# A change to a kernel

A Trainium2 kernel in Tile for eight cores. Each change is traced through the code before it is run; then its result is given, and at the end why.

## The inputs

From the reference program:

~~~python
kernel_name = 'mk_sandwich_d1_jaxref_r4_922294'
~~~

The reference program's inputs, by name, type and shape, before any split over the cores:

~~~text
L0_attn_x: bfloat16 [4, 2048, 256]
L0_attn_w_q: bfloat16 [256, 256]
L0_attn_w_k: bfloat16 [256, 256]
L0_attn_w_v: bfloat16 [256, 256]
L0_attn_w_o: bfloat16 [256, 256]
L0_attn_b_o: bfloat16 [256]
L0_ffn_gate_w: bfloat16 [8, 256]
L0_ffn_gate_b: bfloat16 [8]
L0_ffn_w1: bfloat16 [8, 512, 256]
L0_ffn_b1: bfloat16 [8, 512]
L0_ffn_w3: bfloat16 [8, 512, 256]
L0_ffn_b3: bfloat16 [8, 512]
L0_ffn_w2: bfloat16 [8, 256, 256]
L0_ffn_b2: bfloat16 [8, 256]
L0_ffn_sw1: bfloat16 [512, 256]
L0_ffn_sb1: bfloat16 [512]
L0_ffn_sw3: bfloat16 [512, 256]
L0_ffn_sb3: bfloat16 [512]
L0_ffn_sw2: bfloat16 [256, 256]
L0_ffn_sb2: bfloat16 [256]
~~~

## The kernel

This version passes the check below.

~~~python
from collections import deque
import numpy as np
import concourse.bass as bass
import concourse.tile as tile
from concourse import mybir
from concourse.kernels.custom_comms.mesh import tile_mesh_allgather_device
F32 = mybir.dt.float32
BF = mybir.dt.bfloat16
I32 = mybir.dt.int32
AF = mybir.ActivationFunctionType
OP = mybir.AluOpType
AX = mybir.AxisListType
D = 256
S = 2048
NQ = 1024
NE = 8
BIG = 3.0e38
ALL = [list(range(8))]
def input_shard_spec():
    e = ("core_a", "core_b", "hbm")
    return {
        "L0_attn_x": (("core_a", "core_b"), None, None),
        "L0_ffn_w1": (e, None, None),
        "L0_ffn_w3": (e, None, None),
        "L0_ffn_w2": (e, None, None),
        "L0_ffn_sw1": (e, None),
        "L0_ffn_sw3": (e, None),
        "L0_ffn_sw2": (e, None),
        "L0_ffn_b1": (e, None),
        "L0_ffn_b3": (e, None),
        "L0_ffn_sb1": (e,),
        "L0_ffn_sb3": (e,),
    }
def _key_tok(kt, c):
    p = np.arange(128)
    i = 64 * kt + (p % 64)
    return 2 * i + np.where(p < 64, c, 1 - c)
def _masks():
    m = np.zeros((2, 128, 192), np.float32)
    for c in range(2):
        k = _key_tok(2, c)[:, None]
        t = 2 * (128 + np.arange(64))[None, :] + c
        m[c, :, 0:64] = np.where(k <= t, BIG, 0.0)
        k = _key_tok(1, c)[:, None]
        t = 2 * np.arange(128)[None, :] + c
        m[c, :, 64:192] = np.where((k <= t) | ((k < 196) & (t < 196)), BIG, 0.0)
    return m
def _consts():
    c = np.zeros((128, 133), np.float32)
    c[:, 0:128] = np.eye(128)
    for j in range(4):
        c[32 * j + 16, 129 + j] = 1.0
        c[32 * j + 16, 128] = 1.0
    return c
def kernel(tc, ins, outs):
    nc = tc.nc
    nc_v, nc_s, nc_t, nc_g = nc.vector, nc.scalar, nc.tensor, nc.gpsimd
    x_in = ins["L0_attn_x"]
    out = outs[0]
    pid = nc.partition_id()
    par = pid % 2
    opar = 1 - par
    mask_d = nc.inline_tensor(_masks(), name="mask_c")
    const_d = nc.inline_tensor(_consts(), name="const_c")
    with tc.sbuf_pool(name="w", bufs=1) as wp, tc.sbuf_pool(name="mo", bufs=2) as mp, \
            tc.psum_pool(name="sc", bufs=2) as scp, tc.psum_pool(name="hp", bufs=2) as hp, \
            tc.psum_pool(name="yp", bufs=1) as yp, tc.psum_pool(name="vp", bufs=1) as vp:
        ppc = tc.sbuf_pool(name="pp", bufs=8)
        ppool = ppc.__enter__()
        tmpc = tc.sbuf_pool(name="tmp", bufs=1)
        tp = tmpc.__enter__()
        xv = x_in[0].rearrange("(k i two) d -> two i k d", i=64, two=2)
        def load_x(a):
            xk = mp.tile([128, 4, D], BF, name="xk")
            nc.sync.dma_start(xk[0:64], xv[bass.ds(par, 1), :, a:a + 4, :].rearrange("o i k d -> (o i) k d"))
            nc.sync.dma_start(xk[64:128], xv[bass.ds(opar, 1), :, a:a + 4, :].rearrange("o i k d -> (o i) k d"))
            return xk
        cst = wp.tile([128, 133], BF, name="cst")
        nc_g.dma_start(cst[:], const_d[:, :])
        xks = [load_x(0)]
        wn = tp.tile([128, 4, 2, D], BF, name="wn")
        for n, k in ((1, "w_k"), (0, "w_q"), (2, "w_v"), (3, "w_o")):
            nc.scalar.dma_start(wn[:, n], ins["L0_attn_" + k].rearrange("(a p) d -> p a d", p=128))
        en = tp.tile([128, 2, 4, D], BF, name="en")
        bcol = tp.tile([128, 2, 4, 1], BF, name="bcol")
        e2 = tp.tile([128, 2, D], BF, name="e2")
        sn = tp.tile([32, 2, 2, D], BF, name="sn")
        scol = tp.tile([32, 2, 2, 1], BF, name="scol")
        s2 = tp.tile([32, D], BF, name="s2")
        for n in range(2):
            k = ("1", "3")[n]
            ev_ = ins["L0_ffn_w" + k][0].rearrange("(a p two) d -> p two a d", p=128, two=2)
            nc.sync.dma_start(en[:, n].rearrange("p (q a) d -> p q a d", q=2), ev_)
        for n in range(2):
            k = ("1", "3")[n]
            bv_ = ins["L0_ffn_b" + k][0].rearrange("(a p two) -> p two a", p=128, two=2)
            nc.sync.dma_start(bcol[:, n].rearrange("p (q a) o -> p q a o", q=2), bv_[:, :, :, None])
            nc.sync.dma_start(sn[:, n], ins["L0_ffn_sw" + k].rearrange("(p two) d -> p two d", two=2))
            nc.sync.dma_start(scol[:, n], ins["L0_ffn_sb" + k].rearrange("(p two) -> p two", two=2)[:, :, None])
        nc.sync.dma_start(e2[:], ins["L0_ffn_w2"][0].rearrange("(a p) f -> p a f", p=128))
        nc.sync.dma_start(s2[:], ins["L0_ffn_sw2"][:, :])
        xks.append(load_x(4))
        xo = wp.tile([128, 8, D], BF, name="xo")
        xq = x_in[0].rearrange("(k i two) d -> two i k d", i=128, two=2)
        nc.sync.dma_start(xo[:], xq[bass.ds(par, 1)].rearrange("o i k d -> (o i) k d"))
        kone = wp.tile([128, 1], F32, name="kone")
        nc_v.tensor_copy(kone[:], cst[:, 128:129])
        msk = wp.tile([128, 192], BF, name="msk")
        nc_g.dma_start(msk[:], mask_d[bass.ds(par, 1), :, :].rearrange("o p f -> (o p) f"))
        ident = cst[:, 0:128]
        sel4 = cst[:, 129:133]
        gn = wp.tile([8, D], BF, name="gn")
        nc_g.dma_start(gn[:], ins["L0_ffn_gate_w"][:, :])
        gb = wp.tile([128, 8], F32, name="gb")
        nc_g.dma_start(gb[:], ins["L0_ffn_gate_b"][None, :].to_broadcast([128, 8]))
        b2n = wp.tile([9, D], BF, name="b2n")
        nc_g.dma_start(b2n[0:8], ins["L0_ffn_b2"][:, :])
        nc_g.dma_start(b2n[8:9], ins["L0_ffn_sb2"][None, :])
        def hb(shape, dt, name):
            return hp.tile(shape, dt, name=name, tag="h")
        def big(shape, dt, name):
            return scp.tile(shape, dt, name=name, tag="sc")
        ev = [0]
        def evac(o, i, bias=None):
            ev[0] += 1
            if ev[0] % 2 == 0:
                if bias is None:
                    nc_s.copy(o, i)
                else:
                    nc_s.activation(o, i, AF.Identity, bias=bias)
            else:
                if bias is None:
                    nc_v.tensor_copy(o, i)
                else:
                    nc_v.tensor_scalar(o, i, bias, None, OP.add)
        def rstd(v, n, tagp):
            y = mp.tile([128, n], F32, name=tagp + "y")
            ve = mp.tile([128, n], F32, name=tagp + "ve")
            t = mp.tile([128, n], F32, name=tagp + "t")
            nc_v.tensor_scalar(ve[:], v, 1e-5, None, OP.add)
            nc_v.tensor_scalar(y[:].bitcast(I32), ve[:].bitcast(I32), -0.5, 1597463007.0, OP.mult, OP.add)
            for _ in range(2):
                nc_v.scalar_tensor_tensor(t[:], y[:], -0.5, y[:], OP.mult, OP.mult)
                nc_v.tensor_tensor(t[:], t[:], ve[:], OP.mult)
                nc_v.scalar_tensor_tensor(y[:], t[:], 1.5, y[:], OP.add, OP.mult)
            return y
        def stats(srcs, tagp):
            n = len(srcs)
            bs = mp.tile([128, n, 6], F32, name=tagp + "bs")
            mv = mp.tile([128, n, 2], F32, name=tagp + "mv")
            for i, s_ in enumerate(srcs):
                nc_v.bn_stats(bs[:, i, :], s_)
                nc_v.bn_aggr(mv[:, i, :], bs[:, i, :])
            return mv, rstd(mv[:, :, 1], n, tagp)
        wqk = wp.tile([128, 2, 2, 512], BF, name="wqk")
        nc_g.memset(wqk[:], 0.0)
        wv = wp.tile([128, 2, D], BF, name="wv")
        wo = wp.tile([128, 4, D], BF, name="wo")
        won = tp.tile([128, 2, 16, 32], BF, name="won")
        nc_g.memset(won[:], 0.0)
        KT = wp.tile([128, 4, S], BF, name="KT")
        QT = wp.tile([128, 4, NQ], BF, name="QT")
        V = wp.tile([128, 16, 16, 32], BF, name="V")
        nc_g.memset(V[:, :, :, 16:32], 0.0)
        nc_g.memset(V[:, :, :, 16:17], 1.0)
        def prep_attn():
            for n in (1, 0, 2):
                ps = big([128, 2, 2, 128], BF, "wtp")
                for dk in range(2):
                    for a in range(2):
                        nc_t.transpose(ps[:, dk, a, :], wn[:, n, a, 128 * dk:128 * dk + 128], ident)
                if n < 2:
                    for dk in range(2):
                        evac(wqk[:, n, dk].rearrange("p (h m) -> p h m", m=32)[:, :, 0:16],
                             ps[:, dk].rearrange("p a (h m) -> p (a h) m", m=16))
                else:
                    evac(wv[:].rearrange("p a f -> p (a f)"), ps[:].rearrange("p k a f -> p (k a f)"))
        def prep_wo():
            nc_v.tensor_copy(won[:, :, :, 0:16], wn[:, 3].rearrange("p a (h m) -> p a h m", m=16))
            for b in range(2):
                ps = hb([128, 2, 2, 128], BF, "wtp2")
                for g in range(2):
                    for a in range(2):
                        nc_t.transpose(ps[:, g, a, :], won[:, a].rearrange("p h m -> p (h m)")[:, 128 * (2 * b + g):128 * (2 * b + g) + 128], ident)
                evac(wo[:, 2 * b:2 * b + 2].rearrange("p g o -> p (g o)"), ps[:].rearrange("p g a o -> p (g a o)"))
            nc.sync.dma_start(wo[16:17, 0, :], ins["L0_attn_b_o"][None, :])
        def stage(a):
            ps_ = big if a == 0 else hb
            if len(xks) <= a:
                xks.append(load_x(4 * a))
            xk = xks[a]
            mv, rs = stats([xk[:, i, :] for i in range(4)], "l1")
            yield
            xl = mp.tile([128, 4, D], BF, name="xl")
            for i in range(4):
                eng = nc_v if a == 0 or i % 2 else nc_g
                eng.tensor_scalar(xl[:, i], xk[:, i], mv[:, i, 0:1], rs[:, i:i + 1], OP.subtract, OP.mult)
            yield
            xT = mp.tile([128, 2, 512], BF, name="xT")
            ps = ps_([128, 2, 4, 128], BF, "xtp")
            for i in range(4):
                for dk in range(2):
                    nc_t.transpose(ps[:, dk, i, :], xl[:, i, 128 * dk:128 * dk + 128], ident)
            for dk in range(2):
                evac(xT[:, dk], ps[:, dk].rearrange("p u f -> p (u f)"))
            yield
            c0 = 512 * a
            xq_ = [xT[:, dk].rearrange("p (k f) -> p k f", f=128)[:, :, 0:64] for dk in range(2)]
            for g in range(4):
                ps = ps_([128, 512], F32, "kps")
                for dk in range(2):
                    nc_t.matmul(ps[:], wqk[:, 1, dk, 128 * g:128 * g + 128], xT[:, dk], start=dk == 0, stop=dk == 1)
                evac(KT[:, g, c0:c0 + 512], ps[:], kone[:, 0:1])
                if g % 2:
                    yield
            for g in range(0, 4, 2):
                ps = ps_([128, 2, 256], F32, "qps")
                for w in range(2):
                    for dk in range(2):
                        nc_t.matmul(ps[:, w], wqk[:, 0, dk, 128 * (g + w):128 * (g + w) + 128], xq_[dk], start=dk == 0, stop=dk == 1)
                evac(QT[:, g:g + 2, 256 * a:256 * a + 256], ps[:])
            yield
            for u in range(0, 4, 2):
                ps = ps_([128, 2, D], F32, "vps")
                for w in range(2):
                    for dk in range(2):
                        nc_t.matmul(ps[:, w], xT[:, dk, 128 * (u + w):128 * (u + w) + 128], wv[:, dk], start=dk == 0, stop=dk == 1)
                evac(V[:, 4 * a + u:4 * a + u + 2, :, 0:16], ps[:].rearrange("p w (h m) -> p w h m", m=16))
            yield
        WC = 2880
        mine = tp.tile([128, WC], BF, name="mine")
        wall = wp.tile([128, 8, WC], BF, name="wall")
        wsh = wp.tile([128, 2, 2, 2, 256], BF, name="wsh")
        gT = wp.tile([128, 2, 8], BF, name="gT")
        def prep_experts():
            ec0 = tp.tile([128, 2, 4], F32, name="ec0")
            nc_v.tensor_copy(ec0[:], en[:, :, :, 0])
            for n in range(2):
                for t in range(4):
                    nc_v.tensor_scalar(en[:, n, t], en[:, n, t], ec0[:, n, t:t + 1], None, OP.subtract)
            nc_v.tensor_copy(en[:, :, :, 0:1], bcol[:])
            sc0 = tp.tile([32, 2, 2], F32, name="sc0")
            nc_v.tensor_copy(sc0[:], sn[:, :, :, 0])
            for n in range(2):
                for q in range(2):
                    nc_v.tensor_scalar(sn[:, n, q], sn[:, n, q], sc0[:, n, q:q + 1], None, OP.subtract)
            nc_v.tensor_copy(sn[:, :, :, 0:1], scol[:])
            yield
            for n in range(2):
                for dk in range(2):
                    ps = hb([128, 4, 128], BF, "etp")
                    for t in range(4):
                        nc_t.transpose(ps[:, t], en[:, n, t, 128 * dk:128 * dk + 128], ident)
                    evac(mine[:, 1024 * n + 512 * dk:1024 * n + 512 * dk + 512], ps[:].rearrange("p t f -> p (t f)"))
            ps = hb([128, 2, 2, 128], BF, "etp2")
            for fk in range(2):
                for a in range(2):
                    nc_t.transpose(ps[:, fk, a], e2[:, a, 128 * fk:128 * fk + 128], ident)
            evac(mine[:, 2048:2560], ps[:].rearrange("p k a f -> p (k a f)"))
            ps = hb([128, 320], BF, "etp3")
            for n in range(2):
                for dk in range(2):
                    for q in range(2):
                        o_ = 128 * n + 64 * dk + 32 * q
                        nc_t.transpose(ps[:, o_:o_ + 32], sn[:, n, q, 128 * dk:128 * dk + 128], ident[0:32, 0:32])
            for fk in range(2):
                nc_t.transpose(ps[:, 256 + 32 * fk:256 + 32 * fk + 32], s2[:, 128 * fk:128 * fk + 128], ident[0:32, 0:32])
            evac(mine[:, 2560:2880], ps[:])
            yield
            tile_mesh_allgather_device(tc, wall[:], mine[:], "R p f -> S p R f", replica_groups=ALL)
        def prep_rest():
            ps = hb([128, 2, 8], BF, "gtp")
            for dk in range(2):
                nc_t.transpose(ps[:, dk], gn[:, 128 * dk:128 * dk + 128], ident[0:8, 0:8])
            nc_v.tensor_copy(gT[:], ps[:])
            for n in range(2):
                for dk in range(2):
                    for q in range(2):
                        o_ = 2560 + 128 * n + 64 * dk + 32 * q
                        nc_g.tensor_copy(wsh[:, n, dk, q].rearrange("p (r f) -> p r f", f=32), wall[:, :, o_:o_ + 32])
        def w13(e, n, dk, par_, half):
            if e < 8:
                o_ = 1024 * n + 512 * dk + 256 * par_ + 128 * half
                return wall[:, e, o_:o_ + 128]
            return wsh[:, n, dk, par_, 128 * half:128 * half + 128]
        def w2(e, fk):
            if e < 8:
                return wall[:, e, 2048 + 256 * fk:2048 + 256 * fk + 256]
            return wall[:, :, 2816 + 32 * fk:2816 + 32 * fk + 32]
        cw_d = nc.dram_tensor("cw_d", [4, 8, 256], BF)
        def post(c, ctx):
            q0, nq, T = 256 * c, 256, 2
            tail = c == 3
            at = hb([128, T, D], F32, "at")
            for t in range(T):
                for hg in range(4):
                    nc_t.matmul(at[:, t], ctx[hg][:, 128 * t:128 * t + 128], wo[:, hg], start=hg == 0, stop=hg == 3)
            mv, rs = stats([at[:, t] for t in range(T)], "l2")
            x1 = mp.tile([128, T, D], F32, name="x1")
            for t in range(T):
                nc_v.tensor_scalar(x1[:, t], at[:, t], mv[:, t, 0:1], rs[:, t:t + 1], OP.subtract, OP.mult)
            yield
            nc_v.tensor_tensor(x1[:], x1[:], xo[:, q0 // 128:q0 // 128 + T], OP.add)
            yield
            mv, rs = stats([x1[:, t] for t in range(T)], "l3")
            xt = mp.tile([128, T, D], BF, name="xt")
            for t in range(T):
                nc_v.tensor_scalar(xt[:, t], x1[:, t], mv[:, t, 0:1], rs[:, t:t + 1], OP.subtract, OP.mult)
            yield
            xtT = mp.tile([128, 2, nq], BF, name="xtT")
            ps = hb([128, 2, T, 128], BF, "xtps")
            for t in range(T):
                for dk in range(2):
                    nc_t.transpose(ps[:, dk, t], xt[:, t, 128 * dk:128 * dk + 128], ident)
            nc_v.tensor_copy(xtT[:].rearrange("p k f -> p (k f)"), ps[:].rearrange("p k t f -> p (k t f)"))
            yield
            lg = hb([128, T, 8], F32, "lg")
            for t in range(T):
                for dk in range(2):
                    nc_t.matmul(lg[:, t], xtT[:, dk, 128 * t:128 * t + 128], gT[:, dk], start=dk == 0, stop=dk == 1)
            nc_g.memset(xtT[0:1, 0, :], 1.0)
            mx = mp.tile([128, T, 1], F32, name="mx")
            pr = mp.tile([128, T, 8], F32, name="pr")
            bi = mp.tile([128, T, 8], F32, name="bi")
            m8 = mp.tile([128, T, 8], F32, name="m8")
            su = mp.tile([128, T, 1], F32, name="su")
            cwb = mp.tile([128, T, 9], BF, name="cwb")
            nc_g.memset(cwb[:, :, 8:9], 1.0)
            nc_v.tensor_reduce(out=mx[:, :, 0], in_=lg[:], axis=AX.X, op=OP.max)
            nc_v.tensor_tensor(pr[:], lg[:], mx[:].to_broadcast([128, T, 8]), OP.subtract)
            nc_s.activation(pr[:], pr[:], AF.Exp)
            nc_v.tensor_reduce(out=su[:, :, 0], in_=pr[:], axis=AX.X, op=OP.add)
            nc_v.reciprocal(su[:], su[:])
            nc_v.tensor_tensor(pr[:], pr[:], su[:].to_broadcast([128, T, 8]), OP.mult)
            nc_v.tensor_tensor(bi[:], pr[:], gb[:, None, :].to_broadcast([128, T, 8]), OP.add)
            for t in range(T):
                nc_v.max(m8[:, t], bi[:, t])
            nc_v.tensor_tensor(bi[:], bi[:], m8[:, :, 1:2].to_broadcast([128, T, 8]), OP.is_ge)
            nc_v.tensor_tensor(cwb[:, :, 0:8], bi[:], pr[:], OP.mult)
            yield
            cwT = mp.tile([9, nq], BF, name="cwT")
            ps = hb([9, T, 128], BF, "cwt")
            for t in range(T):
                nc_t.transpose(ps[:, t], cwb[:, t], ident)
            nc_v.tensor_copy(cwT[:], ps[:].rearrange("p t f -> p (t f)"))
            cwB = mp.tile([128, 8, nq], BF, name="cwB")
            cwH = mp.tile([8, nq], BF, name="cwH")
            nc_v.tensor_scalar(cwH[:], cwT[0:8, :], 0.5, None, OP.mult)
            nc.sync.dma_start(cw_d[c], cwH[:])
            nc.sync.dma_start(cwB[:], cw_d[c:c + 1].to_broadcast([128, 8, nq]))
            yield
            moeq.append(moe(c, x1, xtT, cwT, cwB))
        def moe(c, x1, xtT, cwT, cwB):
            q0, nq, T = 256 * c, 256, 2
            tail = c == 3
            y = yp.tile([128, T, D], F32, name="y", tag="y")
            for t in range(T):
                nc_t.matmul(y[:, t], cwT[:, 128 * t:128 * t + 128], b2n[:], start=t == 0, stop=False)
            def down(e, a_, last):
                for t in range(T):
                    for fk in range(2):
                        nc_t.matmul(y[:, t], a_[:, fk, 128 * t:128 * t + 128], w2(e, fk), start=False, stop=last and fk == 1 and t == 1)
            P_ = {}
            def front(n, e, half):
                if half == 0:
                    P_[e] = mp.tile([128, 2, 2, nq], BF, name="pe", bufs=3)
                if tail and n % 3:
                    hh = big([128, 2, 2, nq], F32, "hh")
                    h3, h1 = hh[:, 0], hh[:, 1]
                else:
                    h3, h1 = hb([128, 2, nq], F32, "h3")[:], hb([128, 2, nq], F32, "h1")[:]
                for q in range(2):
                    for dk in range(2):
                        nc_t.matmul(h3[:, q], w13(e, 1, dk, q, half), xtT[:, dk], start=dk == 0, stop=dk == 1)
                for q in range(2):
                    for dk in range(2):
                        nc_t.matmul(h1[:, q], w13(e, 0, dk, q, half), xtT[:, dk], start=dk == 0, stop=dk == 1)
                hs = mp.tile([128, 2, nq], BF, name="hs", bufs=3)
                nc_s.copy(hs[:], h3)
                nc_v.tensor_tensor(P_[e][:, :, half], h1, hs[:], OP.mult)
            def mid(e):
                pe = P_[e]
                nc_v.tensor_scalar(pe[:], pe[:], 7.0, None, OP.min)
                nc_v.tensor_scalar(pe[:, 1], pe[:, 1], -7.0, 1.0, OP.max, OP.add)
                nc_g.tensor_tensor(pe[:, 1], pe[:, 0], pe[:, 1], OP.mult)
            def gate(e):
                th = mp.tile([128, 2, nq], BF, name="th", bufs=3)
                nc_s.activation(th[:], P_[e][:, 0], AF.Tanh, scale=0.851)
                if e < 8 and tail:
                    nc_v.scalar_tensor_tensor(th[:], th[:], 1.0, cwB[:, e:e + 1, :].to_broadcast([128, 2, nq]), OP.add, OP.mult)
                else:
                    nc_v.tensor_scalar(th[:], th[:], 1.0, 0.5 if e == 8 else None, OP.add, OP.mult if e == 8 else OP.bypass)
                    if e < 8:
                        nc_g.tensor_tensor(th[:], th[:], cwB[:, e:e + 1, :].to_broadcast([128, 2, nq]), OP.mult)
                return th
            def act(e, th):
                aa = mp.tile([128, 2, nq], BF, name="aa", bufs=3)
                nc_v.tensor_tensor(aa[:], th[:], P_[e][:, 1], OP.mult)
                return aa
            order = (8, 0, 1, 2, 3, 4, 5, 6, 7)
            th = None
            dq = []
            for n, e in enumerate(order):
                p = order[n - 1] if n else None
                front(2 * n, e, 0)
                if n:
                    th = gate(p)
                if dq:
                    down(*dq.pop(0), False)
                yield
                if n:
                    dq.append((p, act(p, th)))
                front(2 * n + 1, e, 1)
                mid(e)
                yield
            th = gate(7)
            down(*dq.pop(0), False)
            if not tail:
                yield
            aa = act(7, th)
            if not tail:
                yield
            down(7, aa, True)
            mv, rs = stats([y[:, t] for t in range(T)], "l4")
            ln = mp.tile([128, T, D], F32, name="ln")
            for t in range(T):
                nc_v.tensor_scalar(ln[:, t], y[:, t], mv[:, t, 0:1], rs[:, t:t + 1], OP.subtract, OP.mult)
            ot = mp.tile([128, T, D], BF, name="ot")
            (nc_v if tail else nc_g).tensor_tensor(ot[:], ln[:], x1[:], OP.add)
            rx = rxp.tile([128, 8, T, D], BF, name="rx")
            tile_mesh_allgather_device(tc, rx[:], ot[:], "R p t f -> S p R t f", replica_groups=ALL)
            for b in range(4):
                for z in range(2):
                    ov = out[b].rearrange("(k p two) d -> two p k d", p=128, two=2)[z]
                    nc.sync.dma_start(ov[:, T * c:T * c + T], rx[:, 2 * b + z])
            yield
        slots = []
        for c in range(4):
            c0 = len(slots)
            if c == 0:
                slots.append((c, None, [(hg, 2, 128, 128, 128 * hg) for hg in range(4)]))
                slots.append((c, None, [(hg, 3, 192, 64, 64 * hg) for hg in range(4)]))
            for hg in range(4):
                for k in range(2 * c):
                    slots.append((c, hg, [(hg, 2 * k, 0, 256, 0), (hg, 2 * k + 1, 0, 256, 256)]))
                if c == 0:
                    slots.append((c, hg, [(hg, 0, 0, 256, 0), (hg, 1, 0, 256, 256)]))
                else:
                    slots.append((c, hg, [(hg, 4 * c, 0, 256, 256), (hg, 4 * c + 3, 192, 64, 0), (hg, 4 * c + 1, 64, 192, 64)]))
            if c > 0:
                slots.insert(c0 + 2, (c, None, [(hg, 4 * c + 2, 128, 128, 128 * hg) for hg in range(4)]))
        def mtt(ap, m):
            nc_v.tensor_tensor(ap, ap, m, OP.min)
        def mask(P, c, hg, blocks):
            if hg is None:
                w_ = blocks[0][3]
                for b in range(2):
                    v = P[:, b, 0:4 * w_].rearrange("p (g f) -> p g f", f=w_)[:, :, 0:64]
                    mtt(v, msk[:, None, 0:64].to_broadcast([128, 4, 64]))
            elif c == 0:
                mtt(P[:, :, 256:384], msk[:, None, 64:192].to_broadcast([128, 2, 128]))
            elif blocks[0][1] == 4 * c:
                mtt(P[:, :, 256:320], msk[:, None, 0:64].to_broadcast([128, 2, 64]))
                mtt(P[:, 0, 0:128].rearrange("p (g f) -> p g f", f=64), msk[:, None, 0:64].to_broadcast([128, 2, 64]))
                mtt(P[:, 1, 0:128].rearrange("p (g f) -> p g f", f=64), msk[:, None, 0:64].to_broadcast([128, 2, 64]))
        pvt = [None]
        ctxs = {}
        edge = {}
        def pv(c, hg, blocks, Ps):
            todo = [(b_, Ps) for b_ in blocks]
            first = blocks[0][1] == 0
            last = c == 0 or blocks[0][1] == 4 * c
            if first:
                pvt[0] = vp.tile([128, 256], F32, name="pv", tag="pv")
            if last:
                todo += [(b_, P_) for b_, P_ in edge[c] if b_[0] == hg]
            t = pvt[0]
            for n, ((_, kt, lo, w_, off), P_) in enumerate(todo):
                for j in range(4):
                    nc_t.matmul(t[32 * j:32 * j + 32, lo:256], V[:, kt, 4 * hg + j, :], P_[j // 2][:, j % 2, off:off + w_],
                                start=kt == 0, stop=last and n == len(todo) - 1)
            if last:
                cs = mp.tile([128, 256], BF, name="cs", bufs=3)
                nc_v.tensor_copy(cs[:], t[:])
                late.append((c, hg, cs))
        late, late2 = [], []
        def norm():
            while late2:
                c, hg, cs, rx_ = late2.pop(0)
                sb = hb([128, 256], F32, "sb")
                for t in range(2):
                    nc_t.matmul(sb[:, 128 * t:128 * t + 128], rx_[:, t], ident, start=True, stop=True)
                cn = mp.tile([128, 256], BF, name=f"cn{hg}")
                nc_v.tensor_tensor(cn[:], cs[:], sb[:], OP.mult)
                ctxs.setdefault(c, []).append(cn)
                if hg == 3:
                    postq.append(post(c, ctxs[c]))
            while late:
                c, hg, cs = late.pop(0)
                st_ = hb([128, 2, 4], F32, "st")
                for t in range(2):
                    nc_t.matmul(st_[:, t], cs[:, 128 * t:128 * t + 128], sel4, start=True, stop=True)
                rt = mp.tile([128, 2, 4, 1], F32, name="rt")
                nc_v.reciprocal(rt[:, :, :, 0], st_[:])
                rx_ = mp.tile([128, 2, 128], BF, name="rx_")
                nc_g.tensor_copy(rx_[:].rearrange("p t (j m) -> p t j m", m=32), rt[:].to_broadcast([128, 2, 4, 32]))
                late2.append((c, hg, cs, rx_))
        postq, moeq, stq = deque(), deque(), deque()
        def step(q, n=1):
            while n > 0 and q:
                if next(q[0], StopIteration) is StopIteration:
                    q.popleft()
                else:
                    n -= 1
            return n
        prep_attn()
        for _ in stage(0):
            pass
        for _ in prep_experts():
            pass
        prep_wo()
        tmpc.__exit__(None, None, None)
        rxc = tc.sbuf_pool(name="rx", bufs=2, reuse_waits="tile")
        rxp = rxc.__enter__()
        man = tc.manual_schedule(engines={mybir.EngineType.PE, mybir.EngineType.DVE, mybir.EngineType.Activation})
        man.__enter__()
        pend = []
        cur = -1
        stages = [stage(1), stage(2), stage(3)]
        stq.extend(stages)
        for i, (c, hg, blocks) in enumerate(slots):
            if c != cur:
                cur = c
                if c > 0:
                    while stq and stages[c - 1] in stq:
                        step(stq)
                if c == 1:
                    prep_rest()
            Ps = []
            wid = sum(b_[3] for b_ in blocks)
            for h2 in range(2):
                sc = big([128, 2, 512], F32, "sc")
                P = ppool.tile([128, 2, 512], BF, name="P" if hg is not None else "PL", bufs=8 if hg is not None else 4)
                Ps.append(P)
                for g, kt, lo, w_, off in blocks:
                    for b in range(2):
                        j = 2 * h2 + b
                        nc_t.matmul(sc[:, b, off:off + w_], KT[32 * j:32 * j + 32, g, 128 * kt:128 * kt + 128],
                                    QT[32 * j:32 * j + 32, g, 256 * c + lo:256 * c + 256], start=True, stop=True)
                nc_s.activation(P[:, :, 0:wid], sc[:, :, 0:wid], AF.Exp, scale=0.25)
            norm()
            if len(pend) >= 2:
                pv(*pend.pop(0))
            for P in Ps:
                mask(P, c, hg, blocks)
            if hg is None:
                edge.setdefault(c, []).extend((b_, Ps) for b_ in blocks)
            else:
                pend.append((c, hg, blocks, Ps))
            if moeq:
                step(moeq, 1 + (c == 1 or i % 3 == 0))
                if i % 3 == 0:
                    step(stq)
            else:
                step(stq, 2 if i % 2 == 0 or c == 0 else 1)
            if i % 2 == 0:
                step(postq)
        for p_ in pend:
            norm()
            pv(*p_)
        norm()
        norm()
        step(moeq, 1000)
        step(postq, 1000)
        step(moeq, 1000)
        man.__exit__(None, None, None)
        rxc.__exit__(None, None, None)
        ppc.__exit__(None, None, None)
~~~

## The check

Each version is built for the chip and then run in the instruction-level simulator with its race detector on. The run must end, and the outputs must be finite and agree with the reference within bounds. A version can fail by a data race, a semaphore race, a deadlock, NaN or inf, wrong values, a read of memory that it has not written, or a refusal by the build. The simulator fills memory that was never written with NaN and refuses most reads of bytes that still belong to an earlier tile. Tile gives a tile its slot at its first write; tiles of one tag take their slots in the order in which the code first writes them, while other ready work may be reordered; a deadlock over slots is found when the kernel is built. The race detector takes semaphore waits and drains, with what follows from them, as order. Queue order serves between TensorE's matmuls and transposes, except in the row-tile case below; on another engine it does not order a compute instruction's write after an earlier compute instruction's read, whatever the distance. It also counts as data races, when nothing orders them, two engines on one PSUM bank and 32-partition quadrant, reads included; two matmuls from different row tiles of one tiling mode into one bank and quadrant; and two Pool instructions in which different Q7 cores both read or both write the same 16 partitions, the cores being counted from each operand's start partition. A wait on an engine's compute instruction covers its earlier compute instructions. Most reads of SBUF or PSUM bytes last written under another tensor's name are refused, padding included.

## Change 1, to the kernel above

~~~diff
--- before.py
+++ after.py
@@ -190,7 +190,6 @@
                 xks.append(load_x(4 * a))
             xk = xks[a]
             mv, rs = stats([xk[:, i, :] for i in range(4)], "l1")
-            yield
             xl = mp.tile([128, 4, D], BF, name="xl")
             for i in range(4):
                 eng = nc_v if a == 0 or i % 2 else nc_g
@@ -237,13 +236,13 @@
             nc_v.tensor_copy(ec0[:], en[:, :, :, 0])
             for n in range(2):
                 for t in range(4):
-                    nc_v.tensor_scalar(en[:, n, t], en[:, n, t], ec0[:, n, t:t + 1], None, OP.subtract)
+                    nc_g.tensor_scalar(en[:, n, t], en[:, n, t], ec0[:, n, t:t + 1], None, OP.subtract)
             nc_v.tensor_copy(en[:, :, :, 0:1], bcol[:])
             sc0 = tp.tile([32, 2, 2], F32, name="sc0")
             nc_v.tensor_copy(sc0[:], sn[:, :, :, 0])
             for n in range(2):
                 for q in range(2):
-                    nc_v.tensor_scalar(sn[:, n, q], sn[:, n, q], sc0[:, n, q:q + 1], None, OP.subtract)
+                    nc_g.tensor_scalar(sn[:, n, q], sn[:, n, q], sc0[:, n, q:q + 1], None, OP.subtract)
             nc_v.tensor_copy(sn[:, :, :, 0:1], scol[:])
             yield
             for n in range(2):
@@ -422,10 +421,10 @@
                 yield
             down(7, aa, True)
             mv, rs = stats([y[:, t] for t in range(T)], "l4")
-            ln = mp.tile([128, T, D], F32, name="ln")
+            ln = mp.tile([128, T, D], F32, name="ln", bufs=1)
             for t in range(T):
                 nc_v.tensor_scalar(ln[:, t], y[:, t], mv[:, t, 0:1], rs[:, t:t + 1], OP.subtract, OP.mult)
-            ot = mp.tile([128, T, D], BF, name="ot")
+            ot = mp.tile([128, T, D], BF, name="ot", bufs=1)
             (nc_v if tail else nc_g).tensor_tensor(ot[:], ln[:], x1[:], OP.add)
             rx = rxp.tile([128, 8, T, D], BF, name="rx")
             tile_mesh_allgather_device(tc, rx[:], ot[:], "R p t f -> S p R t f", replica_groups=ALL)
@@ -480,31 +479,40 @@
                     nc_t.matmul(t[32 * j:32 * j + 32, lo:256], V[:, kt, 4 * hg + j, :], P_[j // 2][:, j % 2, off:off + w_],
                                 start=kt == 0, stop=last and n == len(todo) - 1)
             if last:
-                cs = mp.tile([128, 256], BF, name="cs", bufs=3)
+                cs = mp.tile([128, 256], BF, name="cs", bufs=6)
                 nc_v.tensor_copy(cs[:], t[:])
-                late.append((c, hg, cs))
-        late, late2 = [], []
-        def norm():
-            while late2:
-                c, hg, cs, rx_ = late2.pop(0)
-                sb = hb([128, 256], F32, "sb")
+                late.setdefault(c, []).append(cs)
+                if hg == 3:
+                    postq.append(after(c, late[c] if c < 3 else late[c][3:]))
+                elif c == 3 and hg == 2:
+                    postq.append(norm(c, late[c][0:3], 2))
+        def norm(c, css, pairs):
+            n = len(css)
+            st_ = hb([128, 4, 2, 4], F32, "st")
+            for k, cs in enumerate(css):
                 for t in range(2):
-                    nc_t.matmul(sb[:, 128 * t:128 * t + 128], rx_[:, t], ident, start=True, stop=True)
-                cn = mp.tile([128, 256], BF, name=f"cn{hg}")
-                nc_v.tensor_tensor(cn[:], cs[:], sb[:], OP.mult)
-                ctxs.setdefault(c, []).append(cn)
-                if hg == 3:
-                    postq.append(post(c, ctxs[c]))
-            while late:
-                c, hg, cs = late.pop(0)
-                st_ = hb([128, 2, 4], F32, "st")
-                for t in range(2):
-                    nc_t.matmul(st_[:, t], cs[:, 128 * t:128 * t + 128], sel4, start=True, stop=True)
-                rt = mp.tile([128, 2, 4, 1], F32, name="rt")
-                nc_v.reciprocal(rt[:, :, :, 0], st_[:])
-                rx_ = mp.tile([128, 2, 128], BF, name="rx_")
-                nc_g.tensor_copy(rx_[:].rearrange("p t (j m) -> p t j m", m=32), rt[:].to_broadcast([128, 2, 4, 32]))
-                late2.append((c, hg, cs, rx_))
+                    nc_t.matmul(st_[:, k, t], cs[:, 128 * t:128 * t + 128], sel4, start=True, stop=True)
+            rt = mp.tile([128, 4, 2, 4, 1], F32, name="rt")
+            nc_v.reciprocal(rt[:, 0:n, :, :, 0], st_[:, 0:n])
+            rx_ = mp.tile([128, 4, 2, 128], BF, name="rx_", bufs=1)
+            (nc_g if n > 1 else nc_v).tensor_copy(rx_[:, 0:n].rearrange("p k t (j m) -> p (k t j) m", m=32),
+                                                  rt[:, 0:n].rearrange("p k t j o -> p (k t j) o").to_broadcast([128, 8 * n, 32]))
+            yield
+            for k0 in range(0, n, 2):
+                m = min(2, n - k0)
+                sb = hb([128, 2, 256], F32, "sb")
+                for k in range(m):
+                    for t in range(2):
+                        nc_t.matmul(sb[:, k, 128 * t:128 * t + 128], rx_[:, k0 + k, t], ident, start=True, stop=True)
+                for k in range(m):
+                    cn = mp.tile([128, 256], BF, name=f"cn{len(ctxs.setdefault(c, []))}")
+                    nc_v.tensor_tensor(cn[:], css[k0 + k][:], sb[:, k], OP.mult)
+                    ctxs[c].append(cn)
+                yield
+        def after(c, css):
+            yield from norm(c, css, 2)
+            yield from post(c, ctxs[c])
+        late = {}
         postq, moeq, stq = deque(), deque(), deque()
         def step(q, n=1):
             while n > 0 and q:
@@ -516,6 +524,9 @@
         prep_attn()
         for _ in stage(0):
             pass
+        stages = [stage(1), stage(2), stage(3)]
+        stq.extend(stages)
+        step(stq)
         for _ in prep_experts():
             pass
         prep_wo()
@@ -526,8 +537,6 @@
         man.__enter__()
         pend = []
         cur = -1
-        stages = [stage(1), stage(2), stage(3)]
-        stq.extend(stages)
         for i, (c, hg, blocks) in enumerate(slots):
             if c != cur:
                 cur = c
@@ -548,7 +557,6 @@
                         nc_t.matmul(sc[:, b, off:off + w_], KT[32 * j:32 * j + 32, g, 128 * kt:128 * kt + 128],
                                     QT[32 * j:32 * j + 32, g, 256 * c + lo:256 * c + 256], start=True, stop=True)
                 nc_s.activation(P[:, :, 0:wid], sc[:, :, 0:wid], AF.Exp, scale=0.25)
-            norm()
             if len(pend) >= 2:
                 pv(*pend.pop(0))
             for P in Ps:
@@ -557,21 +565,23 @@
                 edge.setdefault(c, []).extend((b_, Ps) for b_ in blocks)
             else:
                 pend.append((c, hg, blocks, Ps))
+            if postq and (i % 2 or not moeq or c == 1):
+                step(postq)
+                if c < 2:
+                    step(stq)
+            elif moeq and not (c == 2 and stq and i % 3 == 0):
+                step(moeq)
+            else:
+                step(stq, 2 if c == 0 else 1)
+        for p_ in pend:
+            pv(*p_)
+            step(postq)
+            step(moeq)
+        while postq:
+            step(moeq)
+            step(postq)
             if moeq:
-                step(moeq, 1 + (c == 1 or i % 3 == 0))
-                if i % 3 == 0:
-                    step(stq)
-            else:
-                step(stq, 2 if i % 2 == 0 or c == 0 else 1)
-            if i % 2 == 0:
-                step(postq)
-        for p_ in pend:
-            norm()
-            pv(*p_)
-        norm()
-        norm()
-        step(moeq, 1000)
-        step(postq, 1000)
+                step(moeq)
         step(moeq, 1000)
         man.__exit__(None, None, None)
         rxc.__exit__(None, None, None)
~~~

### Trace

1. The diff, in order.
   - `stage`: the first `yield` goes, leaving six: xl, xT, two in the K loop, Q and V.
   - `prep_experts`: the subtractions on `en` (eight) and `sn` (four) move from VectorE to Pool.
   - `moe`: `ln` and `ot` drop to `bufs=1`.
   - `pv`: `cs` goes to `bufs=6`, `late` becomes a dict, and generators are queued on `postq`.
   - `norm` becomes a generator over up to four `cs` tiles. It uses `st` [128,4,2,4], `rt`, `rx_` with `bufs=1`, `sb` [128,2,256] and `cn0`..`cn3`. `after` chains `norm` and `post`.
   - `stages` is built earlier, and one step runs before `prep_experts`.
   - The main loop makes one choice per slot among `postq`, `moeq` and `stq`, except that while c < 2 the `postq` branch also steps `stq`; the tail loop is new.

2. Pool subtractions. `nc_g.tensor_scalar(en[:, n, t], ..., ec0[:, n, t:t + 1], ...)` has SBUF operands only, starting at partition 0, so each Q7 core keeps its own 16 partitions. `ec0` is written by `nc_v.tensor_copy(ec0[:], ...)` first, and the later `nc_v.tensor_copy(en[:, :, :, 0:1], bcol[:])` is a tracked write after it. Tile supplies these cross-engine waits. This closes, for `sn` too.

3. Shapes in `norm`. `rx_[:, 0:n]` has strides k 256, t 128, j 32, so `(k t j)` merges evenly. `rt` merges with strides 8, 4, 1 into 8n entries, matching `[128, 8 * n, 32]`. `st_` is 128 bytes and `sb` is 2*256*4 = 2048 bytes, one bank each. Every matmul there is a single group with `start=True`; the Trainium skill on PSUM says such a start clears bits and not data, so the neighbouring columns survive. For n = 3 the second trip has m = 1 and touches `sb[:, 0]` only. For c = 3 the queue holds `norm` of three tiles before `after` of the fourth, and `step` only advances `q[0]`, so `ctxs[3]` has four entries before `post` reads it.

4. Space in `mp`, per partition. `cs` adds 3*512 = 1536; `rx_` goes from 2*512 to 2048, adding 1024; `rt` adds about 192; `ln` saves 2048 and `ot` saves 1024. The raw sum falls by about 320 bytes, so space does not grow materially.

5. Slot numbering. c = 0 has two edge slots and four others: i = 0..5. c = 1 has 12+1: i = 6..18. c = 2 has 20+1: i = 19..39. c = 3 has 28+1: i = 40..68. `pv` lags: slots 2..5 are consumed at i = 4..7. The edge slot at i = 8 shortens `pend`, after which the lag is again two. The hg 3 ends for c = 0, 1, 2 are slots 5, 18, 39, consumed at i = 7, 20, 41. `after(0)`, `after(1)`, `after(2)` are queued there.

6. Does `stq` take turns from the experts? Stage 1 has one yield done before the loop. With two steps per slot at c = 0: i = 0 and 1 take yields 2..5; i = 2 takes stage 1's sixth and stage 2's first; i = 3 and 4 take 2..5; i = 5 takes stage 2's sixth and stage 3's first. i = 6..10 finish stage 3, and it is popped at i = 11. From c = 2 on `stq` is empty, so its branch costs `moeq` nothing, and K, Q and V are ready early.

7. Are the `cs` slots enough? `after(0)` runs every slot of c = 1: part one at 7, pairs at 8 and 9. `cs` tiles 0..3 are free by 9. Tile 6 is first written at i = 17 and needs tile 0, which closes. Tiles 4..7 are read at 23 and 25; tile 10 is written at i = 36. This closes too.

8. `post(0)` yields six times, at i = 10..15, and appends `moe(0)` at i = 16. `x1` of c = 0 is first written at i = 10.

9. Pace of `moe(0)`. Its loop has nine trips of two yields, 18. Then come two non-tail yields, and on step 21 `ln`, `ot` and the allgather. Steps 1, 2, 3 fall at i = 17, 18, 19. At i = 20 `after(1)` is waiting, and i is even, so step 4 runs. From there odd slots go to `postq` and even ones to `moeq`: i = 22, 24, ..., 38 give steps 5..13. `after(1)` takes 21, 23, 25 for `norm`, 27 for the second `x1`, and 29..37 for the rest; at 39 it ends and queues `moe(1)`. i = 40 gives step 14.

10. `after(2)` arrives at i = 41 and takes 41, 43, 45 for `norm`. Even slots 42, 44, 46 give `moe(0)` steps 15, 16, 17. At i = 47 `post(2)` runs, with `at = hb(...)`, its matmuls, and
    `nc_v.tensor_scalar(x1[:, t], at[:, t], ...)`.
    This is the third `x1`. The tag is the name `x1` in `mp`, which has `bufs=2`. The slots hold c = 0 and c = 1.

11. Question: is the `x1` of c = 0 released by then? Its last reader is `(nc_v if tail else nc_g).tensor_tensor(ot[:], ln[:], x1[:], OP.add)`, in step 21. At i = 47 only 17 steps are done, four short. The third `x1` write therefore waits on an `ot` that comes later in the code.

12. Question: can a reordering escape? `man` lists PE, DVE and Activation, whose name suggests that their code order is kept; then `ln` on VectorE follows the blocked `x1` write on VectorE and the cycle is closed. The cycle also exists without that assumption. Step 18, at i = 48, is the second half of expert 7, and `front` there takes `h3` and `h1` from tag `h` with two slots. Tiles of one tag are first written in code order, so `at` of c = 2 precedes them and holds one slot until its readers, the `x1` writes, are done. `h3` takes the other slot; `h1` needs `at` released. So `h1` waits on `x1`, `x1` on `ot`, `ot` on `ln` and `y`, and `y` on the expert 7 product that needs `h1`.

13. Does the old loop avoid this? It stepped `moeq` in every slot, `1 + (c == 1 or i % 3 == 0)` times, so 21 steps ended well within c = 2. The new alternation is what starves it.

14. Remaining places. `rx_` with `bufs=1` is used by `norm(1)` at i = 21, after `norm(0)`'s reads at i = 9. The single `ln` and `ot` are written once per `moe`, in order. The `st` and `sb` tiles are consumed before each yield, so no `h` tile is held over one. None of these fails earlier.

15. Weighing: shapes, operands and the `cs` ring close. The one fault is the slot cycle on `x1`, certain from the slot counts with a margin of four steps, and found when the kernel is built. The forecast is a deadlock over slots.

Verdict before the run: it deadlocks (chance of passing: 5 in 100).

### Result

The version deadlocked.

~~~text
concourse.bass_interp.DeadlockException: Deadlock detected!
Tile x1_2541 (needed by I-2542, InstTensorScalarPtr from kernel.py::300) is waiting for a slot of tag 'x1' (without tag= or offset=, a tile's tag is its name) of pool 'mo' (bufs=2); all of that tag's slots are held by x1_1702, x1_965.
Tile pv_2631 (needed by I-2632, InstMatmult from kernel.py::479) is waiting for a slot of tag 'pv' (without tag= or offset=, a tile's tag is its name) of pool 'vp' (bufs=1); all of that tag's slots are held by pv_2310.
If the tiles on a line above must be live at the same time, raise bufs= for their tag or give some of them another tag.
Core 0, ins I-2543, InstTensorScalarPtr from kernel.py::300 deadlocked waiting for instruction I-2542, InstTensorScalarPtr from kernel.py::300 to start in instruction I-2543
Core 0, ins I-2567, InstTensorTensor from kernel.py::397 deadlocked waiting for instruction I-2543, InstTensorScalarPtr from kernel.py::300 to start in instruction I-2567
Core 0, ins I-2580, InstTensorTensor from kernel.py::379 deadlocked waiting for instruction I-2567, InstTensorTensor from kernel.py::397 to start in instruction I-2580
Core 0, ins I-2581, InstTensorScalarPtr from kernel.py::382 deadlocked waiting for instruction I-2580, InstTensorTensor from kernel.py::379 to complete in instruction I-2581
Core 0, ins I-2582, InstTensorScalarPtr from kernel.py::383 deadlocked waiting for instruction I-2581, InstTensorScalarPtr from kernel.py::382 to complete in instruction I-2582
Core 0, ins I-2582, InstTensorScalarPtr from kernel.py::383 deadlocked waiting for instruction I-2580, InstTensorTensor from kernel.py::379 to complete in instruction I-2582
Core 0, ins I-2583, InstTensorTensor from kernel.py::384 deadlocked waiting for instruction I-2581, InstTensorScalarPtr from kernel.py::382 to complete in instruction I-2583
[cut]
~~~

## Trying a fix

Steps 10 to 12 found this fault. The message's x1_2541 at kernel.py::300 is the third x1, written by post(2) at i = 47. Tag 'x1' of pool 'mo' has bufs=2, held by x1_1702 and x1_965, the tiles of c = 0 and 1. Only 17 of the 21 moe(0) steps precede it; its `ot` releases x1. A repair must finish them earlier.

~~~diff
--- before.py
+++ after.py
@@ -571,5 +571,5 @@
                     step(stq)
             elif moeq and not (c == 2 and stq and i % 3 == 0):
-                step(moeq)
+                step(moeq, 2)
             else:
                 step(stq, 2 if c == 0 else 1)
~~~

Two steps per expert turn bring moe(0) to step 21 at i = 34, before the third x1 at 47. Then moe(1) is queued at 37 and reaches step 21 at 56, before post(3) writes the fourth x1 in the tail. The same counts free xtT and cwB. No space is added, and each moe still follows the previous one over the single y. The remaining risk is a race or build fault that the deadlock hid in the new norm or the Pool subtractions. Chance of passing: 82 in 100.

The patched version passed the check.

The run confirms that two expert steps per `moeq` turn in the loop remove the slot cycle, and that the deadlock hid no fault the check can see; the patched version was not run on a chip. It cures the fault without adding a buffer or an extra wait, but gives up part of the change's finer interleaving: one slot can now issue two expert halves. The tail's single `step(moeq)` needs no mending, since `moe(1)` reaches step 21 at i = 56. "A repair must finish them earlier" is too strict: holding `post(2)` back until step 21 is issued, or a third `x1` slot, would also break this wait; neither was run.

## Why change 1 failed

A tile's slot is freed by its last access; where that access, or a write that it depends on, is issued behind a write that needs the slot, on an engine held to code order, the slot never comes free. Here the reader, `ot` of c = 0, is on Pool, but the `ln` it reads is written on VectorE, behind the third `x1`. The message shows VectorE so held: I-2567 waits for I-2543 to start. The `pv` wait is likely a consequence, as its `cs` copy is on VectorE. Before the change step 21 fell at i = 38, the third `x1` at i = 44.

On a chip. The build stops while the instructions are being ordered, so no program exists and nothing reaches a chip.

The trace in hindsight. The forecast was right, and by the real cause: steps 9 to 11, whose slot and step counts recompute exactly.

Step 12 is false in "`h1` needs `at` released". `h3` is freed by `nc_s.copy(hs[:], h3)`, which does not need `h1`, and slots come from a free pool, so `h1` can take that slot. With that link gone, "The cycle also exists without that assumption" does not follow.

Step 13 is false only in the "well" of "ended well within c = 2": step 21 fell at i = 38, and c = 2 ends at 39.

Step 12 also took the held VectorE order from the name `manual_schedule`, a guess that the message settles. The patched version changes only the pace of `moeq`, and its pass agrees with the count in steps 9 to 11.

To carry over. When a change alters how often interleaved generators are stepped under a fixed issue order, count by slot when each ring's oldest tile gets its last access, and compare that with the write that needs its slot (here the third `x1` of two).
